# A change to a kernel

A Trainium2 kernel in raw Bass. Each change is traced through the code before it is run; then its result is given, and at the end why.

## The inputs

The reference program's inputs, by name, type and shape:

~~~text
L0_attn_hidden_states: float32 [4, 256, 512]
L0_attn_Wq: float32 [512, 4096]
L0_attn_bq: float32 [4096]
L0_attn_Wk: float32 [512, 4096]
L0_attn_bk: float32 [4096]
L0_attn_Wv: float32 [512, 4096]
L0_attn_bv: float32 [4096]
L0_attn_Wo: float32 [4096, 512]
L0_attn_bo: float32 [512]
L0_attn_gq: float32 [4096]
L0_attn_gk: float32 [4096]
L0_ffn_lora_A: float32 [8, 16, 512]
L0_ffn_lora_B: float32 [8, 512, 16]
L0_ffn_W: float32 [512, 512]
L0_ffn_bias: float32 [512]
L0_ffn_lora_weights: float32 [8]
L0_c: float32 [4, 512]
L0_wmod: float32 [512, 3072]
~~~

## The kernel

This version passes the check below. Parts that the changes do not touch are left out, as marked.

~~~python
import concourse.bass as bass
from concourse import mybir
from concourse.alu_op_type import AluOpType as ALU
from contextlib import ExitStack
F32 = mybir.dt.float32
F32R = mybir.dt.float32r
ACT = mybir.ActivationFunctionType
AX = mybir.AxisListType
B, S, D = 4, 256, 512
H, HD = 32, 128
INNER = H * HD
T = B * S
P = 128
KT = D // P
NT = T // P
QT = S // P
HALF = T // 2
NG = H // 2
UNITS = 2 * B
NU = NG * UNITS
LN_EPS, RMS_EPS = 1e-5, 1e-6
SOFTMAX_SCALE = HD ** -0.5
NR, RANK = 8, 16
LORA_SCALE = 2.0
PARTS = ((0, 0), (0, 1), (1, 0))
SA, CA, GA, SB, CB, GB = range(6)
LAST_PAIR = {0: (6, 7), 1: (0, 1), 2: (2, 3), 3: (4, 5)}
def after(eng, sem, n):
    if isinstance(n, int) and n <= 0:
        return
    eng.wait_ge(sem, n)
def loop_peeled(eng, n, body):
    body(0)
    with eng.Fori(1, n - 1) as i:
        body(i)
    body(n - 1)
def adaln_block(nc, x, wq, bq, wk, bk, wv, bv, wo, bo, gq, gk, lora_a, lora_b, w_ffn, b_ffn,
                lora_w, c, wmod, out):
    ctx = ExitStack()
    with ctx:
        def sb(name, shape, dt=F32):
            return ctx.enter_context(nc.sbuf_tensor(name, shape, dt))
        def sem(name):
            return ctx.enter_context(nc.semaphore(name))
        qk_dram = nc.dram_tensor("qk_spill", [H, 2, P, T], F32, kind="Internal").ap()
        gate_dram = nc.dram_tensor("gate_rows", [2, B, D], F32, kind="Internal").ap()
        hT = [sb("hT_hi", [P, KT, T], F32R), sb("hT_lo", [P, KT, T], F32R)]
        attn = sb("attn", [P, NT, D])
        v = [sb("v_hi", [P, NT, 2 * HD], F32R), sb("v_lo", [P, NT, 2 * HD], F32R)]
        wv_raw = sb("wv_raw", [P, KT, 2 * HD])
        wvs = [sb("wv_hi", [P, KT, 2 * HD], F32R), sb("wv_lo", [P, KT, 2 * HD], F32R)]
# ... lines 52 to 60 left out
        ident = sb("ident", [P, P])
# ... lines 62 to 66 left out
        cT = sb("cT", [P, KT, B])
        mod1 = sb("mod1", [P, 2, KT, B])
        mod2 = sb("mod2", [P, 2, KT, B])
        stats = sb("stats", [P, NT, 6])
# ... lines 71 to 79 left out
        gate_row = sb("gate_row", [B, 2, D])
        gate_sign = sb("gate_sign", [B, 2, D])
# ... lines 82 to 85 left out
        x_sb = qk_raw[:, :, :, :].rearrange("p j w t -> p (j w t)").rearrange("p (n d) -> p n d", n=NT)
        wmod_a = attn[:, :, :].rearrange("p n d -> p (n d)").rearrange("p (k m) -> p k m", k=KT)
        wmod_b = wstage[:, :].rearrange("p (k m) -> p k m", k=KT)
        h_tmp = [prob[:, n, :, :].rearrange("p q s -> p (q s)") for n in range(2)] + [
            rk[:, n * HALF:(n + 1) * HALF] for n in range(2)]
        ffn_raw = qk_raw[:, 0, :, :].rearrange("p w t -> p (w t)").rearrange("p (o d) -> p o d", o=KT)
        lora_a_raw = qk_raw[:, 1, 0, 0:D]
        lora_b_raw = qk_raw[:, 1, 0, D:2 * D]
# ... lines 94 to 96 left out
        gates = wstage[:, :].rearrange("p (g b d) -> p g b d", g=2, b=B)
# ... lines 98 to 101 left out
        bank = [ctx.enter_context(nc.psum_tensor(f"bank{i}", [P, 512], F32)) for i in range(8)]
# ... lines 103 to 105 left out
        aux_bank = [bank[6], bank[7]]
# ... lines 107 to 109 left out
        dve_step = sem("dve_step")
# ... lines 111 to 122 left out
        rk_mm, rk_ready = sem("rk_mm"), sem("rk_ready")
        wv_in, wo_in, bo_in = sem("wv_in"), sem("wo_in"), sem("bo_in")
        wv_hi, wv_lo, wo_hi, wo_lo = sem("wv_hi_done"), sem("wv_lo_done"), sem("wo_hi_done"), sem("wo_lo_done")
        qk_in = [sem("qk_in0"), sem("qk_in1")]
        k_normed, qk_hi, qk_lo = sem("k_normed"), sem("qk_hi_done"), sem("qk_lo_done")
        score_mm, max_done, negmax_done, exp_done, inv_done, prob_ready = (
            sem("score_mm"), sem("max_done"), sem("negmax_done"), sem("exp_done"), sem("inv_done"), sem("prob_ready"))
        pT_mm, pT_hi, pT_lo = sem("pT_mm"), sem("pT_hi_done"), sem("pT_lo_done")
        o_mm, o_hi, o_lo = sem("o_mm"), sem("o_hi_done"), sem("o_lo_done")
        v_mm, v_hi, v_lo = sem("v_mm"), sem("v_hi_done"), sem("v_lo_done")
        wo_mm, attn_added = sem("wo_mm"), sem("attn_added")
        ffn_in, ffn_mm, ffn_hi, ffn_lo = sem("ffn_in"), sem("ffn_mm"), sem("ffn_hi"), sem("ffn_lo")
        gate_stored, gate_in, bias_in, x_again = (
            sem("gate_stored"), sem("gate_in"), sem("bias_in"), [sem(f"x_again{i}") for i in range(B)])
        gate_mm = sem("gate_mm")
        gate_ready, gate_w_in = sem("gate_ready"), sem("gate_w_in")
        attn_gated, x_under, last_gated, x_done = sem("attn_gated"), sem("x_under"), sem("last_gated"), sem("x_done")
        var2, root2, xn2, h2_mm, h2_affine, h2_hi, h2_lo = (
            sem("var2"), sem("root2"), sem("xn2"), sem("h2_mm"), sem("h2_affine"), sem("h2_hi"), sem("h2_lo"))
        hl_mm, hl_hi, hl_lo = sem("hl_mm"), sem("hl_hi"), sem("hl_lo")
        bias_gated, x_biased, out_mm, out_gated, out_ready, stored = (
            sem("bias_gated"), sem("x_biased"), sem("out_mm"), sem("out_gated"), sem("out_ready"), sem("stored"))
        x_tiles = x.rearrange("b (q p) d -> p (b q) d", p=P)
        out_tiles = out.rearrange("b (q p) d -> p (b q) d", p=P)
# ... lines 147 to 150 left out
        def at(ap, i):
            if isinstance(i, int):
                return ap[i]
            return ap[bass.ds(i, 1)].rearrange("o ... -> (o ...)") if len(ap.shape) == 1 else drop(ap[bass.ds(i, 1)])
        def drop(ap):
            names = "abcdefg"[:len(ap.shape) - 1]
            return ap.rearrange(f"o {' '.join(names)} -> (o {names[0]}) {' '.join(names[1:])}")
        block = ctx.enter_context(nc.Block())
        @block.sync
        def _(sp):
            for t in range(0, NT, 2):
                sp.dma_start(x_sb[:, t:t + 2, :], x_tiles[:, t:t + 2, :]).then_inc(x_in[t // 2], 16)
            def load_w(h, j):
                for w in range(2):
                    sp.dma_start(w_raw[:, j, w], at(w_t[w], h)).then_inc(w_in[j], 16)
            for j in range(2):
                load_w(j, j)
            def pair_a(g):
                for j in range(2):
                    h = 2 * g + j
                    if not (isinstance(g, int) and g == NG - 1):
                        after(sp, w_lo, 2 * h + 2)
                        load_w(h + 2, j)
                    for w in range(2):
                        after(sp, scaled, 4 * h + 2 * w + 2)
                        sp.dma_start(at(qk_dram, h)[w], qk_raw[:, j, w, :]).then_inc(spilled[j], 16)
            loop_peeled(sp, NG, pair_a)
            after(sp, w_lo, 2 * H)
            sp.dma_start(wmod_b[:, :, :], wmod_t[:, :, SB * D:(CB + 1) * D]).then_inc(mod_in, 16)
            def load_qk(g, j):
                for w in range(2):
                    sp.dma_start(qk_raw[:, j, w, :], at(qk_dram, 2 * g + j)[w]).then_inc(qk_in[j], 16)
            for j in range(2):
                after(sp, spilled[j], 32 * NG)
            for j in range(2):
                load_qk(0, j)
            after(sp, rms_mm, 1)
            sp.dma_start(attn[:, :, :], bo.rearrange("(a b d) -> a b d", a=1, b=1).to_broadcast([P, NT, D])).then_inc(bo_in, 16)
            def pair_b(g):
                last = isinstance(g, int) and g == NG - 1
                if not last:
                    for j in range(2):
                        after(sp, qk_lo, 2 * (2 * g + j) + 2)
                        load_qk(g + 1, j)
                if isinstance(g, int) and g == 0:
                    after(sp, mod_ready, 4)
                    for i, m in enumerate((GA, GB)):
                        sp.dma_start(wmod_b[:, :, i * D:(i + 1) * D], wmod_t[:, :, m * D:(m + 1) * D]).then_inc(gate_w_in, 16)
            loop_peeled(sp, NG, pair_b)
            after(sp, qk_lo, 2 * (H - 1))
            sp.dma_start(ffn_raw, w_ffn.rearrange("(o p) d -> p o d", p=P)).then_inc(ffn_in, 16)
            after(sp, qk_lo, 2 * H)
            sp.dma_start(lora_a_raw, lora_a.rearrange("n r d -> (n r) d")).then_inc(ffn_in, 16)
            for n in range(NR):
                sp.dma_start(lora_b_raw.rearrange("p (o n r) -> p o n r", n=NR, r=RANK)[:, :, n, :],
                             lora_b[n].rearrange("(o p) r -> p o r", p=P)).then_inc(ffn_in, 16)
            after(sp, gate_ready, 2)
            sp.dma_start(gate_dram.rearrange("g b d -> b g d"), gate_row[:, :, :]).then_inc(gate_stored, 16)
            sp.wait_ge(gate_stored, 16)
            for g in range(2):
                sp.dma_start(gates[:, g], gate_dram[g].rearrange("(a b) d -> a b d", a=1).to_broadcast([P, B, D])).then_inc(gate_in, 16)
            after(sp, ffn_mm, 6)
            for t in range(0, NT, 2):
                sp.dma_start(x_sb[:, t:t + 2, :], x_tiles[:, t:t + 2, :]).then_inc(x_again[t // 2], 16)
            after(sp, wo_lo, NG)
            sp.dma_start(bias_bc, b_ffn.rearrange("(a d) -> a d", a=1).to_broadcast([P, D])).then_inc(bias_in, 16)
            for t in range(NT):
                after(sp, out_ready, t + 1)
                sp.dma_start(out_tiles[:, t, :], attn[:, t, :]).then_inc(stored, 16)
            sp.wait_ge(stored, 16 * NT)
        @block.gpsimd
        def _(pool):
            nc.gpsimd.memset(ones[:], 1.0).then_inc(ones_ready, 1)
            nc.gpsimd.memset(ident[:], 0.0).then_inc(ident_ready, 1)
            pool.wait_ge(ident_ready, 1)
            nc.gpsimd.affine_select(out=ident[:], in_=ident[:], compare_op=ALU.not_equal, fill=1.0, base=0,
                                    pattern=[[-1, P]], channel_multiplier=1).then_inc(ident_ready, 1)
            pool.dma_start(wv_raw[:, :, :], wv_t[0]).then_inc(wv_in, 16)
            pool.dma_start(wo_raw[:, :, :], wo_t[0]).then_inc(wo_in, 16)
            def pair_a(g):
                for j in range(2):
                    h = 2 * g + j
                    for s in range(4):
                        after(pool, squared, 4 * h + s + 1)
                        after(pool, summed, 4 * h - 4 + s + 1)
                        if isinstance(g, int) and h == 0:
                            nc.gpsimd.tensor_copy(sumsq[:, s], square[:, s]).then_inc(summed, 1)
                        else:
                            nc.gpsimd.tensor_tensor(sumsq[:, s], sumsq[:, s], square[:, s], ALU.add).then_inc(summed, 1)
            def split_lo(dst, raw, hi, done):
                nc.gpsimd.tensor_tensor(dst, raw, hi.bitcast(F32), ALU.subtract).then_inc(done, 1)
            def norm_k(g, j):
                after(pool, qk_in[j], 32 * (g + 1))
                nc.gpsimd.tensor_tensor(qk_raw[:, j, 1, :], qk_raw[:, j, 1, :], rk[:, :], ALU.mult).then_inc(k_normed, 1)
            def lo_qk(g, j):
                for w in range(2):
                    after(pool, qk_hi, 2 * (2 * g + j) + w + 1)
                    split_lo(qks[1][:, j, w, :], qk_raw[:, j, w, :], qks[0][:, j, w, :], qk_lo)
            def lo_wv(g):
                after(pool, wv_hi, g + 1)
                split_lo(wvs[1][:, :, :], wv_raw[:, :, :], wvs[0][:, :, :], wv_lo)
            def lo_wo(g):
                after(pool, wo_hi, g + 1)
                split_lo(wos[1][:, :, :], wo_raw[:, :, :], wos[0][:, :, :], wo_lo)
            lo_wv(0)
            loop_peeled(pool, NG, pair_a)
            lo_qk(0, 0)
            pool.wait_ge(rk_ready, 2)
            norm_k(0, 1)
            lo_qk(0, 1)
            def pair_b(g):
                last = isinstance(g, int) and g == NG - 1
                if not last:
                    after(pool, wv_lo, g + 1)
                    pool.dma_start(wv_raw[:, :, :], at(wv_t, g + 1)).then_inc(wv_in, 16)
                    norm_k(g + 1, 0)
                    lo_wv(g + 1)
                    lo_qk(g + 1, 0)
                lo_wo(g)
                if not last:
                    after(pool, wo_lo, g + 1)
                    pool.dma_start(wo_raw[:, :, :], at(wo_t, g + 1)).then_inc(wo_in, 16)
                    norm_k(g + 1, 1)
                    lo_qk(g + 1, 1)
            loop_peeled(pool, NG, pair_b)
            pool.wait_ge(gate_in, 32)
            for t in range(NT):
                pool.wait_ge(attn_added, 8 * (NG - 2) + t + 1)
                pool.wait_ge(x_again[t // 2], 16)
                nc.gpsimd.tensor_tensor(attn[:, t], attn[:, t], gates[:, 0, t // QT], ALU.mult).then_inc(attn_gated, 1)
                pool.wait_ge(attn_gated, t + 1)
                nc.gpsimd.tensor_tensor(attn[:, t], attn[:, t], x_sb[:, t], ALU.add).then_inc(x_under, 1)
            pool.wait_ge(bias_in, 16)
            for b in range(B):
                after(pool, x_biased, 2 * b - 2)
                nc.gpsimd.tensor_tensor(gb_bias[:, b % 2], gates[:, 1, b], bias_bc, ALU.mult).then_inc(bias_gated, 1)
                pool.wait_ge(bias_gated, b + 1)
                for t in (2 * b, 2 * b + 1):
                    pool.wait_ge(xn2, t + 1)
                    nc.gpsimd.tensor_tensor(x_sb[:, t], x_sb[:, t], gb_bias[:, b % 2], ALU.add).then_inc(x_biased, 1)
        @block.scalar
        def _(act):
# ... lines 293 to 295 left out
            lw = lora_w.rearrange("(n a b) -> n a b", a=1, b=1)
            act.dma_start(lora_coef[:, 0:1], lw.to_broadcast([NR, RANK, 1])).then_inc(small_in, 16)
            act.dma_start(wmod_a[:, :, :], wmod_t[:, :, 0:2 * D]).then_inc(mod_in, 16)
            act.wait_ge(small_in, 112)
# ... lines 300 to 313 left out
            def pair_a(g):
                for j in range(2):
                    h = 2 * g + j
                    for s in range(4):
                        w = s // 2
                        after(act, proj_mm, 4 * h + s + 1)
                        after(act, summed, 4 * h - 4 + s + 1)
                        if s == 0:
                            after(act, vec_now_a, h + 1)
                        nc.scalar.activation(square[:, s], bank[4 * j + s][:, :], ACT.Square,
                                             bias=vec_now[:, j, w:w + 1]).then_inc(squared, 1)
            def hi_copy(dst, src, done):
                nc.scalar.activation(dst, src, ACT.Copy).then_inc(done, 1)
            def hi_wv(g):
                after(act, wv_in, 16 * (g + 1))
                after(act, v_mm, 8 * g)
                hi_copy(wvs[0][:, :, :], wv_raw[:, :, :], wv_hi)
            def hi_wo(g):
                after(act, wo_in, 16 * (g + 1))
                after(act, wo_mm, 8 * g)
                hi_copy(wos[0][:, :, :], wo_raw[:, :, :], wo_hi)
            def hi_qk(g, j, w):
                h = 2 * g + j
                if w:
                    after(act, k_normed, h + 1)
                else:
                    after(act, qk_in[j], 32 * (g + 1))
                after(act, score_mm, 4 * (h - 1))
                if isinstance(g, int) and g == 0:
                    act.wait_ge(proj_mm, 4 * H)
                hi_copy(qks[0][:, j, w, :], qk_raw[:, j, w, :], qk_hi)
            def hi_v(n, s):
                after(act, v_mm, n + 1)
                hi_copy(v[0][:, s, :], aux_bank[s % 2][:, 0:2 * HD], v_hi)
            def exp(g, u, i):
                b = i % B
                after(act, negmax_done, u + 1)
                after(act, pT_mm, u - 1)
                for q in range(QT):
                    t = QT * b + q
                    nc.scalar.activation(prob[:, i % 2, q, :], s_bank[i % 2][:, q * S:(q + 1) * S], ACT.Exp,
                                         scale=qscale[:, 0, t:t + 1], bias=negmax[:, i % 2, q:q + 1],
                                         accum_out=rowsum[:, i % 2, q:q + 1]).then_inc(exp_done, 1)
            def hi_pT(u, i):
                after(act, pT_mm, u + 1)
                after(act, o_mm, u - 1)
                hi_copy(pT[0][:, i % 2, :, :], pT_bank[i % 2][:, :].rearrange("p (k q) -> p k q", k=QT), pT_hi)
            def hi_o(u, i, h):
                j, b = divmod(i, B)
                after(act, o_mm, u + 1)
                if b == 0:
                    after(act, vec_now_b, h + 1)
                nc.scalar.activation(oT[0][:, j, b * S:(b + 1) * S], o_bank[i % 2][:, 0:S], ACT.Identity,
                                     bias=vec_now[:, j, 4:5]).then_inc(o_hi, 1)
            def root(b):
                act.wait_ge(var2, b + 1)
                nc.scalar.activation(norm[:, 1, 2 * b:2 * b + 2], norm[:, 0, 2 * b:2 * b + 2], ACT.Sqrt).then_inc(root2, 1)
# ... lines 371 to 388 left out
            def pair_b(g):
                first, last = isinstance(g, int) and g == 0, isinstance(g, int) and g == NG - 1
                for i in range(UNITS):
                    u = UNITS * g + i
                    if not (last and i + 1 >= UNITS):
                        hi_pT(u + 1, (i + 1) % UNITS)
                    if i == 0 and not last:
                        hi_wv(g + 1)
# ... lines 397 to 400 left out
                    if i in (5, 6) and not last:
                        hi_qk(g + 1, 1, i - 5)
                    if not (last and i + 3 >= UNITS):
                        exp(g, u + 3, (i + 3) % UNITS)
                    hi_o(u, i, 2 * g + i // B)
                    if i >= B and not last:
                        for t in range(2):
                            s = 2 * (i - B) + t
                            hi_v(8 * (g + 1) + s, s)
                    if last:
                        for n in LAST_PAIR.get(i, ()):
                            hi_ffn(n)
                        if i > B + 1:
                            root(i - B - 2)
            def hi_ffn(n):
                if n >= 6:
                    return
                act.wait_ge(ffn_mm, n + 1)
                ps = aux_bank[n % 2]
                if n < 4:
                    hi_copy(ffnT[0][:, n, :], ps[:, :], ffn_hi)
                elif n == 4:
                    hi_copy(aT[0], ps[:, :], ffn_hi)
                else:
                    act.wait_ge(dve_step, 1)
                    nc.scalar.activation(bT[0], ps[:, :], ACT.Copy, scale=lora_coef[:, 1:2]).then_inc(ffn_hi, 1)
            loop_peeled(act, NG, pair_b)
            def affine(b):
                for half in range(2):
# ... lines 430 to 440 left out
            def hi_hl(b):
                act.wait_ge(hl_mm, b + 1)
                hi_copy(hlT[0][:, b * S:(b + 1) * S], bank[2 + b % 2][:, 0:S], hl_hi)
# ... lines 444 to 451 left out
        def _(dve):
            steps = [0]
            def link(ins):
                steps[0] += 1
                ins.then_inc(dve_step, 1)
                dve.wait_ge(dve_step, steps[0])
            def newton(y, var, tmp):
                link(nc.vector.tensor_tensor(tmp, y, y, ALU.mult))
                link(nc.vector.tensor_tensor(tmp, tmp, var, ALU.mult))
                link(nc.vector.tensor_scalar(tmp, tmp, -0.5, 1.5, ALU.mult, ALU.add))
                return nc.vector.tensor_tensor(y, y, tmp, ALU.mult)
# ... lines 463 to 466 left out
            link(nc.vector.reciprocal(c_row[:, 2, :], c_row[:, 1, :]))
            nc.vector.tensor_tensor(c_row[:, 1, :], c_row[:, 0, :], c_row[:, 2, :], ALU.mult).then_inc(c_ready, 1)
            for t in range(NT):
                if t % 2 == 0:
# ... lines 471 to 478 left out
            dve.wait_ge(cT_mm, 1)
            nc.vector.tensor_copy(cT[:, :, :], bank[0][:, 0:KT * B].rearrange("p (k b) -> p k b", k=KT)).then_inc(cT_ready, 1)
            dve.wait_ge(root_ready, 1)
            link(nc.vector.reciprocal(norm[:, 2, :], norm[:, 1, :]))
            link(newton(norm[:, 2, :], norm[:, 0, :], norm[:, 3, :]))
            for t in range(NT):
                nc.vector.tensor_scalar(x_sb[:, t, :], x_sb[:, t, :], mv[:, t, 0:1], norm[:, 2, t:t + 1],
                                        ALU.subtract, ALU.mult).then_inc(xn_ready, 1)
            def modulation(dst, ps, n):
                cols = ps[:, 0:2 * KT * B].rearrange("p (m k b) -> p m k b", m=2, k=KT)
                dve.wait_ge(mod_mm, n + 1)
                nc.vector.tensor_copy(dst[:, 0], cols[:, 0]).then_inc(mod_ready, 1)
                nc.vector.tensor_scalar(dst[:, 1], cols[:, 1], 1.0, None, ALU.add).then_inc(mod_ready, 1)
            def split_w(g, j):
                h = 2 * g + j
                after(dve, w_in[j], 32 * (g + 1))
                after(dve, proj_mm, 4 * (h - 1))
                for w in range(2):
                    nc.vector.tensor_copy(ws[0][:, j, w], w_raw[:, j, w]).then_inc(w_hi, 1)
                for w in range(2):
                    after(dve, w_hi, 2 * h + w + 1)
                    nc.vector.tensor_tensor(ws[1][:, j, w], w_raw[:, j, w], ws[0][:, j, w].bitcast(F32),
                                            ALU.subtract).then_inc(w_lo, 1)
            def take_vectors(h, j, done):
                src = vec[:, :, h:h + 1] if isinstance(h, int) else vec[:, :, bass.ds(h, 1)]
                nc.vector.tensor_scalar(vec_now[:, j, :], src.rearrange("p a o -> p (a o)"), 1.0, None, ALU.mult).then_inc(done, 1)
            split_w(0, 0)
            modulation(mod1, bank[1], 0)
# ... lines 507 to 517 left out
            def pair_a(g):
                for j in range(2):
# ... lines 520 to 528 left out
                    for s in range(4):
                        w, half = divmod(s, 2)
                        after(dve, squared, 4 * h + s + 1)
                        nc.vector.tensor_scalar(qk_raw[:, j, w, half * HALF:(half + 1) * HALF], bank[4 * j + s][:, :],
                                                vec_now[:, j, w:w + 1], vec_now[:, j, 2 + w:3 + w],
                                                ALU.add, ALU.mult).then_inc(scaled, 1)
            loop_peeled(dve, NG, pair_a)
            def lo_v(n, s):
                after(dve, v_hi, n + 1)
                nc.vector.tensor_tensor(v[1][:, s, :], aux_bank[s % 2][:, 0:2 * HD], v[0][:, s, :].bitcast(F32),
                                        ALU.subtract).then_inc(v_lo, 1)
            for s in range(2):
                lo_v(s, s)
            dve.wait_ge(rms_mm, 1)
            nc.vector.tensor_scalar(rms[:, 0, :], bank[2][:, 0:2 * NT], 1.0 / INNER, RMS_EPS, ALU.mult, ALU.add).then_inc(rms_var, 1)
            dve.wait_ge(rms_root, 1)
            link(nc.vector.reciprocal(rms[:, 2, :], rms[:, 1, :]))
# ... lines 546 to 555 left out
            dve.wait_ge(rk_ready, 2)
            nc.vector.tensor_tensor(qk_raw[:, 0, 1, :], qk_raw[:, 0, 1, :], rk[:, :], ALU.mult).then_inc(k_normed, 1)
            for s in range(4, NT):
                lo_v(s, s)
            def maxima(u, i):
                b = i % B
                after(dve, score_mm, u + 1)
                nc.vector.tensor_reduce(rowmax[:, i % 2, :], s_bank[i % 2][:, :].rearrange("p (q s) -> p q s", q=QT),
                                        AX.X, ALU.max).then_inc(max_done, 1)
                after(dve, max_done, u + 1)
                nc.vector.tensor_tensor(negmax[:, i % 2, :], rowmax[:, i % 2, :], qscale[:, 1, QT * b:QT * (b + 1)],
                                        ALU.mult).then_inc(negmax_done, 1)
            def normalise(u, i):
                after(dve, exp_done, QT * (u + 1))
                nc.vector.reciprocal(rowinv[:, i % 2, :], rowsum[:, i % 2, :]).then_inc(inv_done, 1)
                after(dve, inv_done, u + 1)
                for q in range(QT):
                    last = nc.vector.tensor_scalar(prob[:, i % 2, q, :], prob[:, i % 2, q, :], rowinv[:, i % 2, q:q + 1],
                                                   None, ALU.mult)
                last.then_inc(prob_ready, 1)
            def lo_pT(u, i):
                after(dve, pT_hi, u + 1)
                nc.vector.tensor_tensor(pT[1][:, i % 2, :, :], pT_bank[i % 2][:, :].rearrange("p (k q) -> p k q", k=QT),
                                        pT[0][:, i % 2, :, :].bitcast(F32), ALU.subtract).then_inc(pT_lo, 1)
            def lo_o(u, i, h):
                j, b = divmod(i, B)
                after(dve, o_hi, u + 1)
                after(dve, vec_now_b, h + 1)
                nc.vector.scalar_tensor_tensor(out=oT[1][:, j, b * S:(b + 1) * S], in0=o_bank[i % 2][:, 0:S],
                                               scalar=vec_now[:, j, 4:5], in1=oT[0][:, j, b * S:(b + 1) * S].bitcast(F32),
                                               op0=ALU.add, op1=ALU.subtract).then_inc(o_lo, 1)
            def add_attn(g, t):
                after(dve, wo_mm, 8 * g + t + 1)
                nc.vector.tensor_tensor(attn[:, t, :], aux_bank[t % 2][:, :], attn[:, t, :], ALU.add).then_inc(attn_added, 1)
            def residual(b):
                for t in (2 * b, 2 * b + 1):
                    dve.wait_ge(wo_mm, 8 * (NG - 1) + t + 1)
                    dve.wait_ge(x_under, t + 1)
                    nc.vector.tensor_tensor(x_sb[:, t, :], aux_bank[t % 2][:, :], gates[:, 0, b, :], ALU.mult).then_inc(last_gated, 1)
                    dve.wait_ge(last_gated, t + 1)
                    nc.vector.tensor_tensor(x_sb[:, t, :], x_sb[:, t, :], attn[:, t, :], ALU.add).then_inc(x_done, 1)
                    dve.wait_ge(x_done, t + 1)
                    link(nc.vector.bn_stats(stats[:, t, :], x_sb[:, t, :]))
                    last = nc.vector.bn_aggr(mv[:, t, :], stats[:, t, :])
                link(last)
                nc.vector.tensor_scalar(norm[:, 0, 2 * b:2 * b + 2], mv[:, 2 * b:2 * b + 2, 1], LN_EPS, None, ALU.add).then_inc(var2, 1)
            def normed(b):
                two = slice(2 * b, 2 * b + 2)
                dve.wait_ge(root2, b + 1)
                link(nc.vector.reciprocal(norm[:, 2, two], norm[:, 1, two]))
                link(newton(norm[:, 2, two], norm[:, 0, two], norm[:, 3, two]))
                for t in (2 * b, 2 * b + 1):
                    nc.vector.tensor_scalar(attn[:, t, :], x_sb[:, t, :], mv[:, t, 0:1], norm[:, 2, t:t + 1],
                                            ALU.subtract, ALU.mult).then_inc(xn2, 1)
            maxima(0, 0)
            maxima(1, 1)
# ... lines 612 to 615 left out
            normalise(2, 2)
            dve.wait_ge(bo_in, 16)
            def pair_b(g):
                first, last = isinstance(g, int) and g == 0, isinstance(g, int) and g == NG - 1
                for i in range(UNITS):
                    u = UNITS * g + i
                    if not (last and i + 1 >= UNITS):
                        lo_pT(u + 1, (i + 1) % UNITS)
                    if not (last and i + 3 >= UNITS):
                        maxima(u + 3, (i + 3) % UNITS)
                    if i < B and not first:
                        for t in (2 * i, 2 * i + 1):
                            add_attn(g - 1, t)
                    if not (last and i + 3 >= UNITS):
                        normalise(u + 3, (i + 3) % UNITS)
                    if i % B == 0:
                        after(dve, o_hi, UNITS * (g - 1) + i + B)
                        take_vectors(2 * g + i // B, i // B, vec_now_b)
                    lo_o(u, i, 2 * g + i // B)
                    if i >= B and not last:
                        for s in (2 * (i - B), 2 * (i - B) + 1):
                            lo_v(8 * (g + 1) + s, s)
                    if first and i == B - 1:
                        modulation(mod2, aux_bank[0], 1)
                    if last:
                        for n in LAST_PAIR.get(i, ()):
                            lo_ffn(n)
                        if i > B:
                            residual(i - B - 1)
                        if i == UNITS - 1:
                            normed(0)
            def lo_ffn(n):
                ps = aux_bank[n % 2]
                if n < 6:
                    dve.wait_ge(ffn_hi, n + 1)
                if n < 4:
                    nc.vector.tensor_tensor(ffnT[1][:, n, :], ps[:, :], ffnT[0][:, n, :].bitcast(F32), ALU.subtract).then_inc(ffn_lo, 1)
                elif n == 4:
                    nc.vector.tensor_tensor(aT[1], ps[:, :], aT[0].bitcast(F32), ALU.subtract).then_inc(ffn_lo, 1)
                elif n == 5:
                    nc.vector.scalar_tensor_tensor(out=bT[1], in0=ps[:, :], scalar=lora_coef[:, 1:2], in1=bT[0].bitcast(F32),
                                                   op0=ALU.mult, op1=ALU.subtract).then_inc(ffn_lo, 1)
                else:
                    m = n - 6
                    dve.wait_ge(gate_mm, m + 1)
                    link(nc.vector.tensor_copy(gate_row[:, m, :], ps[0:B, :]))
                    link(nc.vector.tensor_scalar(gate_sign[:, m, :], gate_row[:, m, :], 0.0, 2.0, ALU.is_ge, ALU.mult))
                    link(nc.vector.tensor_scalar(gate_sign[:, m, :], gate_sign[:, m, :], 1.0, None, ALU.subtract))
                    link(nc.vector.tensor_tensor(gate_row[:, m, :], gate_row[:, m, :], gate_sign[:, m, :], ALU.mult))
                    nc.vector.scalar_tensor_tensor(out=gate_row[:, m, :], in0=gate_row[:, m, :], scalar=0.25,
                                                   in1=gate_sign[:, m, :], op0=ALU.max, op1=ALU.mult).then_inc(gate_ready, 1)
            loop_peeled(dve, NG, pair_b)
            def lo_h2(b):
                for half in range(2):
                    n = 2 * b + half
                    dve.wait_ge(h2_hi, n + 1)
                    part = (slice(None), slice(2 * half, 2 * half + 2), slice(b * S, (b + 1) * S))
                    nc.vector.tensor_tensor(hT[1][part], h2_tmp[:, n % 2, :].rearrange("p (k t) -> p k t", k=2),
                                            hT[0][part].bitcast(F32), ALU.subtract).then_inc(h2_lo, 1)
            def lo_hl(b):
                dve.wait_ge(hl_hi, b + 1)
                nc.vector.tensor_tensor(hlT[1][:, b * S:(b + 1) * S], bank[2 + b % 2][:, 0:S],
                                        hlT[0][:, b * S:(b + 1) * S].bitcast(F32), ALU.subtract).then_inc(hl_lo, 1)
            def finish(b):
                for t in (2 * b, 2 * b + 1):
                    dve.wait_ge(out_mm, t + 1)
                    nc.vector.tensor_tensor(attn[:, t, :], bank[4 + t % 2][:, :], gates[:, 1, b, :], ALU.mult).then_inc(out_gated, 1)
                    dve.wait_ge(out_gated, t + 1)
                    dve.wait_ge(x_biased, t + 1)
                    nc.vector.tensor_tensor(attn[:, t, :], attn[:, t, :], x_sb[:, t, :], ALU.add).then_inc(out_ready, 1)
            residual(B - 1)
            for b in range(B + 1):
                if b + 1 < B:
                    normed(b + 1)
                if b < B:
                    lo_h2(b)
                    lo_hl(b)
                if b >= 1:
                    finish(b - 1)
        @block.tensor
        def _(pe):
            mm = nc.tensor.matmul
            def product(out_, lhs, rhs, steps):
                n = len(steps) * len(PARTS)
                for i, (k, (a, b)) in enumerate([(k, p) for k in steps for p in PARTS]):
                    last = mm(out_, lhs(a, k), rhs(b, k), start=i == 0, stop=i == n - 1)
                return last
            pe.wait_ge(ident_ready, 2)
            pe.wait_ge(c_ready, 1)
            for k in range(KT):
                last = nc.tensor.transpose(bank[0][:, k * B:(k + 1) * B], c_row[:, 1, k * P:(k + 1) * P], ident[0:B, 0:B])
            last.then_inc(cT_mm, 1)
            for i in range(5):
                last = nc.tensor.transpose(bank[2][:, i * H:(i + 1) * H], vec_rows[:, i, :], ident[0:H, 0:H])
            last.then_inc(vec_mm, 1)
            def mod_columns(ps, w, tiles=range(2 * KT)):
                for m in tiles:
                    for k in range(KT):
                        last = mm(ps[:, m * B:(m + 1) * B], w[:, k, m * P:(m + 1) * P], cT[:, k, :],
                                  start=k == 0, stop=k == KT - 1)
                return last
            def x_transposes(n):
                half, k = divmod(n, KT)
                pe.wait_ge(xn_ready, 4 * half + 4)
                for t in range(4):
                    last = nc.tensor.transpose(bank[n][:, t * P:(t + 1) * P], x_sb[:, 4 * half + t, k * P:(k + 1) * P], ident[:])
                last.then_inc(hT_mm, 1)
# ... lines 723 to 748 left out
            def values(g, s):
                n = 8 * g + s
                after(pe, wv_lo, g + 1)
                if s == 0 and isinstance(g, int) and g == 1:
                    pe.wait_ge(mod_ready, 4)
                if s < 2 and isinstance(g, int) and g == 0:
                    pe.wait_ge(scaled, 4 * H)
                elif s >= 2 or (isinstance(g, int) and g == 1):
                    after(pe, v_lo, n - 1)
                else:
                    after(pe, attn_added, 8 * (g - 2) + 6 + s + 1)
                product(aux_bank[s % 2][:, 0:2 * HD], lambda a, k: hT[a][:, k, s * P:(s + 1) * P],
                        lambda b, k: wvs[b][:, k, :], range(KT)).then_inc(v_mm, 1)
# ... lines 762 to 776 left out
            def scores(g, u, i):
                j, b = divmod(i, B)
                if b == 0:
                    after(pe, qk_lo, 2 * (2 * g + j) + 2)
                for q in range(QT):
                    rows = slice(b * S + q * P, b * S + (q + 1) * P)
                    last = product(s_bank[i % 2][:, q * S:(q + 1) * S], lambda a, _: qks[a][:, j, 0, rows],
                                   lambda a, _: qks[a][:, j, 1, b * S:(b + 1) * S], [0])
                last.then_inc(score_mm, 1)
            def transposes(u, i):
                after(pe, prob_ready, u + 1)
                after(pe, pT_lo, u - 1)
                for k in range(QT):
                    for q in range(QT):
                        last = nc.tensor.transpose(pT_bank[i % 2][:, k * S + q * P:k * S + (q + 1) * P],
                                                   prob[:, i % 2, q, k * P:(k + 1) * P], ident[:])
                last.then_inc(pT_mm, 1)
            def weigh(g, u, i):
                j, b = divmod(i, B)
                after(pe, pT_lo, u + 1)
                after(pe, v_lo, 8 * g + 2 * b + 2)
                after(pe, o_lo, u - 1)
                product(o_bank[i % 2][:, 0:S], lambda a, k: v[a][:, 2 * b + k, j * HD:(j + 1) * HD],
                        lambda a, k: pT[a][:, i % 2, k, :], range(QT)).then_inc(o_mm, 1)
            def project(g, t):
                after(pe, wo_lo, g + 1)
                after(pe, o_lo, 8 * g + B + t // 2 + 1)
                if isinstance(g, int) and g == NG - 1:
                    if t < 2:
                        pe.wait_ge(ffn_lo, 4 + t + 1)
                    else:
                        pe.wait_ge(last_gated, t - 1)
                elif isinstance(g, int) and g == NG - 2 and t >= 2:
                    if t < 4:
                        pe.wait_ge(gate_ready, t - 1)
                    else:
                        pe.wait_ge(ffn_lo, t - 3)
                elif t >= 2:
                    after(pe, attn_added, 8 * g + t - 1)
                else:
                    after(pe, v_lo, 8 * (g + 1) + 6 + t + 1)
                product(aux_bank[t % 2][:, :], lambda a, j: oT[a][:, j, t * P:(t + 1) * P],
                        lambda a, j: wos[a][:, j, :], range(2)).then_inc(wo_mm, 1)
            def ffn_weights(n):
                ps = aux_bank[n % 2]
                if n == 0:
                    pe.wait_ge(ffn_in, 16 * (2 + NR))
                if n == 6:
                    pe.wait_ge(gate_w_in, 32)
                pe.wait_ge(attn_added, 8 * (NG - 2) + (n - 6 if n >= 6 else n + 2) + 1)
                if n < 6:
                    for i in range(KT):
                        src = (ffn_raw[:, i, n * P:(n + 1) * P] if n < 4 else
                               (lora_a_raw if n == 4 else lora_b_raw)[:, i * P:(i + 1) * P])
                        last = nc.tensor.transpose(ps[:, i * P:(i + 1) * P], src, ident[:])
                else:
                    for k in range(KT):
                        last = mm(ps[0:B, :], cT[:, k, :], wmod_b[:, k, (n - 6) * D:(n - 5) * D],
                                  start=k == 0, stop=k == KT - 1)
                last.then_inc(ffn_mm if n < 6 else gate_mm, 1)
            pe.wait_ge(rk_ready, 2)
            scores(0, 0, 0)
            scores(0, 1, 1)
            transposes(0, 0)
            scores(0, 2, 2)
            def pair_b(g):
                first, last = isinstance(g, int) and g == 0, isinstance(g, int) and g == NG - 1
                for i in range(UNITS):
                    u = UNITS * g + i
                    if not (last and i + 1 >= UNITS):
                        transposes(u + 1, (i + 1) % UNITS)
                    if not (last and i + 3 >= UNITS):
                        scores(g + (i + 3) // UNITS, u + 3, (i + 3) % UNITS)
                    if i < B and not first:
                        for t in (2 * i, 2 * i + 1):
                            project(g - 1, t)
                    if last:
                        for n in LAST_PAIR.get(i, ()):
                            ffn_weights(n)
                    if i < B and first:
                        if i == 0:
                            pe.wait_ge(mod_in, 32)
                            pe.wait_ge(v_lo, 8)
                        last_mm = mod_columns(aux_bank[0], wmod_b, (2 * i, 2 * i + 1))
                        if i == B - 1:
                            last_mm.then_inc(mod_mm, 1)
                    weigh(g, u, i)
                    if i >= B and not last:
                        for s in (2 * (i - B), 2 * (i - B) + 1):
                            values(g + 1, s)
                    if i > B and last:
                        for t in (2 * (i - B - 1), 2 * (i - B - 1) + 1):
                            project(g, t)
            loop_peeled(pe, NG, pair_b)
            for t in range(NT - 2, NT):
                project(NG - 1, t)
            def h2_transposes(b):
                pe.wait_ge(xn2, 2 * b + 2)
                for half in range(2):
                    n = 2 * b + half
                    after(pe, h2_affine, 2 * (n - 2) + 2)
                    for i in range(2):
                        for q in range(QT):
                            k = 2 * half + i
                            last = nc.tensor.transpose(bank[half][:, i * S + q * P:i * S + (q + 1) * P],
                                                       attn[:, 2 * b + q, k * P:(k + 1) * P], ident[:])
                    last.then_inc(h2_mm, 1)
            def lora_down(b):
                pe.wait_ge(h2_lo, 2 * b + 2)
                after(pe, hl_lo, b - 1)
                product(bank[2 + b % 2][:, 0:S], lambda a, k: aT[a][:, k * P:(k + 1) * P],
                        lambda a, k: hT[a][:, k, b * S:(b + 1) * S], range(KT)).then_inc(hl_mm, 1)
            def ffn(b):
                for t in (2 * b, 2 * b + 1):
                    ps = bank[4 + t % 2]
                    after(pe, out_gated, t - 1)
                    rows = slice(t * P, (t + 1) * P)
                    for k in range(KT):
                        for a, c_ in PARTS:
                            mm(ps[:, :], hT[a][:, k, rows], ffnT[c_][:, k, :], start=k == 0 and a == c_, stop=False)
                    pe.wait_ge(hl_lo, b + 1)
                    for i, (a, c_) in enumerate(PARTS):
                        last = mm(ps[:, :], hlT[a][:, rows], bT[c_], start=False, stop=i == len(PARTS) - 1)
                    last.then_inc(out_mm, 1)
# ... lines 901 to 908 left out
_INS = ["L0_attn_hidden_states", "L0_attn_Wq", "L0_attn_bq", "L0_attn_Wk", "L0_attn_bk", "L0_attn_Wv", "L0_attn_bv",
        "L0_attn_Wo", "L0_attn_bo", "L0_attn_gq", "L0_attn_gk", "L0_ffn_lora_A", "L0_ffn_lora_B", "L0_ffn_W",
        "L0_ffn_bias", "L0_ffn_lora_weights", "L0_c", "L0_wmod"]
def kernel(**inputs):
# ... lines 913 to 917 left out
    for name in _INS:
        a = np.ascontiguousarray(inputs[name])
        arrays[f"in_{name}"] = a
        args.append(nc.dram_tensor(f"in_{name}", a.shape, mybir.dt.from_np(a.dtype), kind="ExternalInput").ap())
    args.append(nc.dram_tensor("out_x", (B, S, D), F32, kind="ExternalOutput").ap())
# ... lines 923 to 926 left out
~~~

## The check

Each version is built for the chip and then run in the instruction-level simulator with its race detector on. The run must end, and the outputs must be finite and agree with the reference within bounds. A version can fail by a data race, a semaphore race, a deadlock, NaN or inf, wrong values, a read of memory that it has not written, or a refusal by the build. The simulator fills memory that was never written with NaN and refuses most reads of bytes that still belong to an earlier tile.

## Change 1, to the kernel above

~~~diff
--- before.py
+++ after.py
@@ -24,7 +24,7 @@
 LORA_SCALE = 2.0
 PARTS = ((0, 0), (0, 1), (1, 0))
 SA, CA, GA, SB, CB, GB = range(6)
-LAST_PAIR = {0: (6, 7), 1: (0, 1), 2: (2, 3), 3: (4, 5)}
+LAST_PAIR = {0: (0, 1), 1: (2, 3), 2: (4, 5)}
 def after(eng, sem, n):
     if isinstance(n, int) and n <= 0:
         return
@@ -134,7 +134,7 @@
         ffn_in, ffn_mm, ffn_hi, ffn_lo = sem("ffn_in"), sem("ffn_mm"), sem("ffn_hi"), sem("ffn_lo")
         gate_stored, gate_in, bias_in, x_again = (
             sem("gate_stored"), sem("gate_in"), sem("bias_in"), [sem(f"x_again{i}") for i in range(B)])
-        gate_mm = sem("gate_mm")
+        gate_mm, lora_in = sem("gate_mm"), sem("lora_in")
         gate_ready, gate_w_in = sem("gate_ready"), sem("gate_w_in")
         attn_gated, x_under, last_gated, x_done = sem("attn_gated"), sem("x_under"), sem("last_gated"), sem("x_done")
         var2, root2, xn2, h2_mm, h2_affine, h2_hi, h2_lo = (
@@ -196,19 +196,20 @@
                     after(sp, mod_ready, 4)
                     for i, m in enumerate((GA, GB)):
                         sp.dma_start(wmod_b[:, :, i * D:(i + 1) * D], wmod_t[:, :, m * D:(m + 1) * D]).then_inc(gate_w_in, 16)
+                if last:
+                    after(sp, gate_ready, 2)
+                    sp.dma_start(gate_dram.rearrange("g b d -> b g d"), gate_row[:, :, :]).then_inc(gate_stored, 16)
+                    sp.wait_ge(gate_stored, 16)
+                    for g in range(2):
+                        sp.dma_start(gates[:, g], gate_dram[g].rearrange("(a b) d -> a b d", a=1).to_broadcast([P, B, D])).then_inc(gate_in, 16)
             loop_peeled(sp, NG, pair_b)
             after(sp, qk_lo, 2 * (H - 1))
             sp.dma_start(ffn_raw, w_ffn.rearrange("(o p) d -> p o d", p=P)).then_inc(ffn_in, 16)
             after(sp, qk_lo, 2 * H)
-            sp.dma_start(lora_a_raw, lora_a.rearrange("n r d -> (n r) d")).then_inc(ffn_in, 16)
+            sp.dma_start(lora_a_raw, lora_a.rearrange("n r d -> (n r) d")).then_inc(lora_in, 16)
             for n in range(NR):
                 sp.dma_start(lora_b_raw.rearrange("p (o n r) -> p o n r", n=NR, r=RANK)[:, :, n, :],
-                             lora_b[n].rearrange("(o p) r -> p o r", p=P)).then_inc(ffn_in, 16)
-            after(sp, gate_ready, 2)
-            sp.dma_start(gate_dram.rearrange("g b d -> b g d"), gate_row[:, :, :]).then_inc(gate_stored, 16)
-            sp.wait_ge(gate_stored, 16)
-            for g in range(2):
-                sp.dma_start(gates[:, g], gate_dram[g].rearrange("(a b) d -> a b d", a=1).to_broadcast([P, B, D])).then_inc(gate_in, 16)
+                             lora_b[n].rearrange("(o p) r -> p o r", p=P)).then_inc(lora_in, 16)
             after(sp, ffn_mm, 6)
             for t in range(0, NT, 2):
                 sp.dma_start(x_sb[:, t:t + 2, :], x_tiles[:, t:t + 2, :]).then_inc(x_again[t // 2], 16)
@@ -276,9 +277,10 @@
             pool.wait_ge(gate_in, 32)
             for t in range(NT):
                 pool.wait_ge(attn_added, 8 * (NG - 2) + t + 1)
+                nc.gpsimd.tensor_tensor(attn[:, t], attn[:, t], gates[:, 0, t // QT], ALU.mult).then_inc(attn_gated, 1)
+            for t in range(NT):
+                pool.wait_ge(attn_gated, t + 1)
                 pool.wait_ge(x_again[t // 2], 16)
-                nc.gpsimd.tensor_tensor(attn[:, t], attn[:, t], gates[:, 0, t // QT], ALU.mult).then_inc(attn_gated, 1)
-                pool.wait_ge(attn_gated, t + 1)
                 nc.gpsimd.tensor_tensor(attn[:, t], attn[:, t], x_sb[:, t], ALU.add).then_inc(x_under, 1)
             pool.wait_ge(bias_in, 16)
             for b in range(B):
@@ -413,8 +415,6 @@
                         if i > B + 1:
                             root(i - B - 2)
             def hi_ffn(n):
-                if n >= 6:
-                    return
                 act.wait_ge(ffn_mm, n + 1)
                 ps = aux_bank[n % 2]
                 if n < 4:
@@ -588,14 +588,19 @@
                 after(dve, wo_mm, 8 * g + t + 1)
                 nc.vector.tensor_tensor(attn[:, t, :], aux_bank[t % 2][:, :], attn[:, t, :], ALU.add).then_inc(attn_added, 1)
             def residual(b):
-                for t in (2 * b, 2 * b + 1):
+                two = (2 * b, 2 * b + 1)
+                for t in two:
                     dve.wait_ge(wo_mm, 8 * (NG - 1) + t + 1)
                     dve.wait_ge(x_under, t + 1)
                     nc.vector.tensor_tensor(x_sb[:, t, :], aux_bank[t % 2][:, :], gates[:, 0, b, :], ALU.mult).then_inc(last_gated, 1)
+                for t in two:
                     dve.wait_ge(last_gated, t + 1)
                     nc.vector.tensor_tensor(x_sb[:, t, :], x_sb[:, t, :], attn[:, t, :], ALU.add).then_inc(x_done, 1)
+                for t in two:
                     dve.wait_ge(x_done, t + 1)
-                    link(nc.vector.bn_stats(stats[:, t, :], x_sb[:, t, :]))
+                    last = nc.vector.bn_stats(stats[:, t, :], x_sb[:, t, :])
+                link(last)
+                for t in two:
                     last = nc.vector.bn_aggr(mv[:, t, :], stats[:, t, :])
                 link(last)
                 nc.vector.tensor_scalar(norm[:, 0, 2 * b:2 * b + 2], mv[:, 2 * b:2 * b + 2, 1], LN_EPS, None, ALU.add).then_inc(var2, 1)
@@ -637,31 +642,33 @@
                             lo_v(8 * (g + 1) + s, s)
                     if first and i == B - 1:
                         modulation(mod2, aux_bank[0], 1)
+                        dve.wait_ge(bo_in, 16)
+                    if first and i == UNITS - 1:
+                        clamp_gates()
                     if last:
                         for n in LAST_PAIR.get(i, ()):
                             lo_ffn(n)
+                        if i == UNITS - 1:
+                            normed(0)
                         if i > B:
                             residual(i - B - 1)
-                        if i == UNITS - 1:
-                            normed(0)
             def lo_ffn(n):
                 ps = aux_bank[n % 2]
-                if n < 6:
-                    dve.wait_ge(ffn_hi, n + 1)
+                dve.wait_ge(ffn_hi, n + 1)
                 if n < 4:
                     nc.vector.tensor_tensor(ffnT[1][:, n, :], ps[:, :], ffnT[0][:, n, :].bitcast(F32), ALU.subtract).then_inc(ffn_lo, 1)
                 elif n == 4:
                     nc.vector.tensor_tensor(aT[1], ps[:, :], aT[0].bitcast(F32), ALU.subtract).then_inc(ffn_lo, 1)
-                elif n == 5:
+                else:
                     nc.vector.scalar_tensor_tensor(out=bT[1], in0=ps[:, :], scalar=lora_coef[:, 1:2], in1=bT[0].bitcast(F32),
                                                    op0=ALU.mult, op1=ALU.subtract).then_inc(ffn_lo, 1)
-                else:
-                    m = n - 6
+            def clamp_gates():
+                for m in range(2):
+                    ps = aux_bank[m][0:B, :]
                     dve.wait_ge(gate_mm, m + 1)
-                    link(nc.vector.tensor_copy(gate_row[:, m, :], ps[0:B, :]))
-                    link(nc.vector.tensor_scalar(gate_sign[:, m, :], gate_row[:, m, :], 0.0, 2.0, ALU.is_ge, ALU.mult))
+                    link(nc.vector.tensor_scalar(gate_sign[:, m, :], ps, 0.0, 2.0, ALU.is_ge, ALU.mult))
                     link(nc.vector.tensor_scalar(gate_sign[:, m, :], gate_sign[:, m, :], 1.0, None, ALU.subtract))
-                    link(nc.vector.tensor_tensor(gate_row[:, m, :], gate_row[:, m, :], gate_sign[:, m, :], ALU.mult))
+                    link(nc.vector.tensor_tensor(gate_row[:, m, :], ps, gate_sign[:, m, :], ALU.mult))
                     nc.vector.scalar_tensor_tensor(out=gate_row[:, m, :], in0=gate_row[:, m, :], scalar=0.25,
                                                    in1=gate_sign[:, m, :], op0=ALU.max, op1=ALU.mult).then_inc(gate_ready, 1)
             loop_peeled(dve, NG, pair_b)
@@ -683,9 +690,10 @@
                     dve.wait_ge(out_gated, t + 1)
                     dve.wait_ge(x_biased, t + 1)
                     nc.vector.tensor_tensor(attn[:, t, :], attn[:, t, :], x_sb[:, t, :], ALU.add).then_inc(out_ready, 1)
+            normed(1)
             residual(B - 1)
             for b in range(B + 1):
-                if b + 1 < B:
+                if 1 <= b and b + 1 < B:
                     normed(b + 1)
                 if b < B:
                     lo_h2(b)
@@ -803,37 +811,37 @@
                 after(pe, o_lo, 8 * g + B + t // 2 + 1)
                 if isinstance(g, int) and g == NG - 1:
                     if t < 2:
-                        pe.wait_ge(ffn_lo, 4 + t + 1)
+                        pe.wait_ge(attn_added, 8 * (NG - 2) + 6 + t + 1)
                     else:
                         pe.wait_ge(last_gated, t - 1)
                 elif isinstance(g, int) and g == NG - 2 and t >= 2:
-                    if t < 4:
-                        pe.wait_ge(gate_ready, t - 1)
-                    else:
-                        pe.wait_ge(ffn_lo, t - 3)
+                    pe.wait_ge(ffn_lo, t - 1)
                 elif t >= 2:
                     after(pe, attn_added, 8 * g + t - 1)
                 else:
                     after(pe, v_lo, 8 * (g + 1) + 6 + t + 1)
+                    pe.wait_ge(gate_ready, t + 1)
                 product(aux_bank[t % 2][:, :], lambda a, j: oT[a][:, j, t * P:(t + 1) * P],
                         lambda a, j: wos[a][:, j, :], range(2)).then_inc(wo_mm, 1)
             def ffn_weights(n):
-                ps = aux_bank[n % 2]
                 if n == 0:
-                    pe.wait_ge(ffn_in, 16 * (2 + NR))
-                if n == 6:
-                    pe.wait_ge(gate_w_in, 32)
-                pe.wait_ge(attn_added, 8 * (NG - 2) + (n - 6 if n >= 6 else n + 2) + 1)
-                if n < 6:
-                    for i in range(KT):
-                        src = (ffn_raw[:, i, n * P:(n + 1) * P] if n < 4 else
-                               (lora_a_raw if n == 4 else lora_b_raw)[:, i * P:(i + 1) * P])
-                        last = nc.tensor.transpose(ps[:, i * P:(i + 1) * P], src, ident[:])
-                else:
+                    pe.wait_ge(ffn_in, 16)
+                if n == 4:
+                    pe.wait_ge(lora_in, 16 * (1 + NR))
+                pe.wait_ge(attn_added, 8 * (NG - 2) + n + 1)
+                for i in range(KT):
+                    src = (ffn_raw[:, i, n * P:(n + 1) * P] if n < 4 else
+                           (lora_a_raw if n == 4 else lora_b_raw)[:, i * P:(i + 1) * P])
+                    last = nc.tensor.transpose(aux_bank[n % 2][:, i * P:(i + 1) * P], src, ident[:])
+                last.then_inc(ffn_mm, 1)
+            def gate_rows():
+                pe.wait_ge(gate_w_in, 32)
+                for m in range(2):
+                    pe.wait_ge(v_lo, 16 + m - 1)
                     for k in range(KT):
-                        last = mm(ps[0:B, :], cT[:, k, :], wmod_b[:, k, (n - 6) * D:(n - 5) * D],
+                        last = mm(aux_bank[m][0:B, :], cT[:, k, :], wmod_b[:, k, m * D:(m + 1) * D],
                                   start=k == 0, stop=k == KT - 1)
-                last.then_inc(ffn_mm if n < 6 else gate_mm, 1)
+                    last.then_inc(gate_mm, 1)
             pe.wait_ge(rk_ready, 2)
             scores(0, 0, 0)
             scores(0, 1, 1)
@@ -864,6 +872,8 @@
                     if i >= B and not last:
                         for s in (2 * (i - B), 2 * (i - B) + 1):
                             values(g + 1, s)
+                    if first and i == UNITS - 1:
+                        gate_rows()
                     if i > B and last:
                         for t in (2 * (i - B - 1), 2 * (i - B - 1) + 1):
                             project(g, t)
~~~

### Trace

1. Inventory, in diff order.
 - `LAST_PAIR` holds only (0,1), (2,3), (4,5), at i=0, 1, 2.
 - New semaphore `lora_in`.
 - SP: the `gate_dram` store and `gates` loads move into `pair_b` at `last`; the nine LoRA loads count on `lora_in`.
 - Pool: gating of `attn` and adding of `x_sb` become two loops.
 - ACT: the `n >= 6` return goes.
 - DVE: `residual` is split into four loops; a second `bo_in` wait; `clamp_gates` runs at g=0, i=7 without the PSUM copy; `normed(0)` and `normed(1)` come earlier.
 - PE: `project` waits change; `ffn_weights` loses the gates; `gate_rows` uses banks 6 and 7 at g=0, i=7.
 - Lines 94-101, 397-400 and 430-451, among others, are left out; nothing below guesses at them.

2. `LAST_PAIR`: ACT, DVE and PE all read it, so all issue n=0..5 in the same order. `hi_ffn` and `lo_ffn` never see 6 or 7, so the removed return had no remaining use.

3. `lora_in`: one increment of 16 for `lora_a_raw` and `NR`=8 for `lora_b_raw` give 144. PE waits `16 * (1 + NR)` = 144 at n=4, and n=5 follows on PE. `ffn_in` now receives one DMA, and n=0 waits 16. Both counts are full totals, so no partial completion can meet them. One more semaphore is taken from the 256 on the core, of which some are reserved.

4. Gate weights. Is `wmod_b` loaded when `gate_rows` runs? SP in `pair_b(0)` waits `mod_ready` 4, set at DVE i=3, then loads with `gate_w_in` reaching 32. PE waits 32 at i=7. The loads start after the `mod2` columns were read, through `mod_mm` and `modulation`. Closed.

5. Banks before `gate_rows`. At g=0, i=7 PE issues `values(1, 6)` on bank 6 (n=14) and `values(1, 7)` on bank 7 (n=15). m=0 waits `v_lo` 15, which is `lo_v(14)`; m=1 waits 16, which is `lo_v(15)`. Each `lo_v` waited for its `v_hi`, so ACT has also left the bank. The matmuls start with `start=k == 0`.

6. Banks after it. The next PE writes are `project(0,0)` and `project(0,1)` in pair 1. They take the `else` branch: `v_lo` 15 and 16, then `gate_ready` 1 and 2. The `gate_ready` increment sits on the last clamp instruction, whose predecessors reading `ps` were linked. In later pairs these waits are already met. `values(2, 0)` waits `attn_added` 7, which is `add_attn(0, 6)`. Closed.

7. Clamp operands. `tensor_scalar` reads PSUM and writes SBUF; `tensor_tensor(gate_row, ps, gate_sign)` has one PSUM input, within the Trainium skill's limit of one PSUM tensor input per VectorE instruction. sign = 2·(x≥0)−1, then |x|, then max 0.25, times sign: the same values as before. Every dependent pair has a `link`. The six links lie in `body(0)`, outside the Fori, so `steps` counts each once. `gate_row` is first written by the multiply and first read by the `max` instruction after a link.

8. Can g=0, i=7 deadlock? DVE waits `gate_mm` after `lo_pT(8)`, `lo_o(7)` and `lo_v(14)`, `lo_v(15)`. PE needs `pT_lo` 9 and `o_lo` 7 for `weigh(7)`, then `v_lo` 13 to 16: all issued before the clamp. SP needs only `mod_ready` 4 after prologue-fed `qk_lo`. No cycle.

9. `gates` and `wmod_b` are views of `wstage`, 4096 elements per partition each. Does the earlier `gates` DMA overwrite weights in use? `gate_ready` 2 follows `gate_mm` 2, which follows the last read. The region was held by the weights from pair 0 until the last pair in the old order, so no other tenant is displaced there. The broadcast waits `gate_stored` 16. The inner `for g` follows the computation of `last` and is harmless.

10. Last pair on PE.
 - i=0: `project(14,0)`, `project(14,1)`; `ffn_weights(0)` waits `attn_added` 113, n=1 waits 114.
 - i=1: `project(14,2)` waits `ffn_lo` 1, t=3 waits 2; n=2, 3 wait 115, 116.
 - i=2: t=4, 5 wait `ffn_lo` 3, 4; n=4, 5 wait 117, 118.
 - i=3: t=6, 7 wait 5, 6.
 - i=5: `project(15,0)` waits `attn_added` 119, t=1 waits 120.

 Each is the previous reader of that bank. DVE's total is 15·8 = 120, so the last value is reachable.

11. Liveness there. `lo_ffn(0)` at DVE i=0 needs ACT's `hi_ffn(0)`, after `hi_o` of i=0, which needs `weigh` of PE i=0; none waits on i=1. `ffn_in` needs `qk_lo` 62, from Pool's pair 14. The same shape holds at i=1, 2. Could unseen `hi_wo` placement now cycle? It needs `project(14,7)`, formerly gated by `ffn_lo` 4 from ACT i=2, now by `ffn_lo` 6, also from ACT i=2. A place before `hi_ffn` at i=2 would already have blocked, so later places stay safe.

12. `ffnT[0]` is written one unit earlier, `aT` and `bT` too; their storage is unseen. ACT waits `ffn_mm`, and the Trainium skill states that matmuls complete in program order, so earlier PE reads (the j=0 scores, the values) are finished. No printed reader conflicts.

13. Pool. Loop one gates t after `attn_added` 112+t+1, with `gate_in` 32 passed. Loop two waits `attn_gated` t+1 and `x_again[t // 2]` before adding. `x_again` needs `ffn_mm` 6, independent of Pool. DVE reads `gates` and overwrites `x_sb[:, t]` only after `x_under` t+1. Closed.

14. `residual(0)` at i=5 waits `wo_mm` 121 and 122, both issued by PE at i=5 without needing `last_gated`. `residual(0)` lets t=2, 3 pass at i=6 with `last_gated` 1, 2. The second `bn_stats` carries the link; the Trainium skill describes VectorE's queue as strict FIFO, but FIFO issue alone is not completion. The completion evidence is the unchanged pair of `bn_aggr` under one `link(last)`, followed by a read of both `mv` entries: the same ordering on the same engine, and that version passes.

15. `normed(0)` at i=7 needs `root2` 1, from ACT i=6, fed by `residual(0)` at i=5. `normed(1)` after the loop needs `root(1)` at ACT i=7, fed by `residual(1)`. Neither needs `residual(2)` or `residual(3)`. The tail guard skips `normed(1)` at b=0 and runs 2 and 3 at b=1, 2, so each runs once and `xn2` still counts in order. PE reaches `h2_transposes(0)` only after `project(15,6)` waited `o_lo` 128, so banks 0 and 1 do not rely on the moved `normed`. The extra `bo_in` wait is already met.

16. Forecast: no fault found. The riskiest new access is `gate_rows` writing banks 6 and 7 between `values(1,·)` and `project(0,·)`; it is closed by `pe.wait_ge(v_lo, 16 + m - 1)` before and `pe.wait_ge(gate_ready, t + 1)` after. Residual doubt lies in unseen aliases of `ffnT`, `aT` and `bT`. The version should pass.

Verdict before the run: it passes the check (chance of passing: 89 in 100).

### Result

The version passed the check.

## Why change 1 passed

A near version failed with a data race:

~~~text
PsumBankConflict: PSUM bank conflict (core 0): PE WRITE(bank6) and the earlier DVE READ(bank6) both use PSUM bank 6, partitions 0-31, and nothing orders them: the earlier instruction is DVE instruction #447 and engine PE is only synchronized with DVE instructions through #446.
Prior Instruction I-1657 : DVE TensorScalarPtr wait:S[gate_mm]>=1 out=[dt.float32@gate_sign_set:[[1024, 4], [1, 512]]] in=[dt.float32@bank6_set:[[512, 4], [1, 512]], 0, 2] op0=AluOpType.is_ge reverse0=False op1=AluOpType.mult reverse1=False apply_transpose=False is_tensor_scalar_addr=False is_scalar_tensor_tensor=False is_tensor_tensor_scan=False negate_second_output=False  update:S[dve_step]++1
[cut]
~~~

From that version to this one:

~~~diff
--- before.py
+++ after.py
@@ -817,10 +817,9 @@
                 elif isinstance(g, int) and g == NG - 2 and t >= 2:
                     pe.wait_ge(ffn_lo, t - 1)
-                elif isinstance(g, int) and g == 0 and t < 2:
-                    pe.wait_ge(gate_ready, t + 1)
                 elif t >= 2:
                     after(pe, attn_added, 8 * g + t - 1)
                 else:
                     after(pe, v_lo, 8 * (g + 1) + 6 + t + 1)
+                    pe.wait_ge(gate_ready, t + 1)
                 product(aux_bank[t % 2][:, :], lambda a, j: oT[a][:, j, t * P:(t + 1) * P],
                         lambda a, j: wos[a][:, j, :], range(2)).then_inc(wo_mm, 1)
~~~

The risk is bank 6 and bank 7 between `clamp_gates` and the next `project`. `gate_rows` fills them at g=0, i=7, and DVE reads each twice. `project(0, 0)` and `project(0, 1)` overwrite them in pair 1. Their `v_lo` waits of 15 and 16 cover only `lo_v(14)` and `lo_v(15)`, which DVE issues before the clamp. `pe.wait_ge(gate_ready, t + 1)` in the `else` branch adds the order: `gate_ready` rises on the last clamp instruction, after both bank reads were linked.

The near version waited too, but under `isinstance(g, int) and g == 0 and t < 2`. `loop_peeled` runs pair 1 inside `eng.Fori(1, n - 1)`, so `project(g - 1, t)` gets no Python int. No call emits that wait: `body(0)` skips `project`, and the last body passes 14 and 15. The message fits: PE writes bank 6 against the DVE `is_ge` read, #447, with PE synchronized only through #446, likely `lo_v(15)`, awaited as `v_lo` 16.

The rule comes from code and message: a Python test on a loop register picks no iteration. The PSUM page adds that two engines on one bank and quadrant must be kept apart.

On a chip. No chip run of this version is shown, and a pass in the simulator leaves that open.

The trace in hindsight. The forecast was right. Step 6 decided it: `project(0,0)` and `project(0,1)` take the `else` branch and meet `gate_ready`. It did not say that g is a loop register there.

Step 1, "Lines 94-101, 397-400 and 430-451": line 97, the `gates` view on which step 9 rests, and lines 441 to 443, `hi_hl`, are printed.

Step 8, "needs `pT_lo` 9 and `o_lo` 7": `weigh(7)` waits `pT_lo` 8 and `o_lo` 6.

Step 13, "independent of Pool": the path to `ffn_mm` 6 needs `lora_in`, behind Pool's `qk_lo` 64; Pool issues that earlier, so no cycle.

Step 14, "the same ordering on the same engine": formerly a linked `bn_stats` stood between the two `bn_aggr`; now they are adjacent, and the first `bn_stats` has no own link.

Steps 11 and 12 rested on left-out lines; the pass settles their doubts for the simulator.

To carry over. When a change adds a one-time reader of a shared PSUM bank, check that the next writer's wait is really emitted: with a peeled first trip, trip 1 runs with a loop register, so `isinstance(g, int) and g == 0` on `g - 1` never selects it.
